# A change to a kernel

A Trainium2 kernel in raw Bass. Each change is traced through the code before it is run; then its result is given, and at the end why.

## The inputs

From the reference program:

~~~python
kernel_name = 'mk_adj_resnorm_d2_adj_r2_b9aadf'
_drawn_inputs = setup_inputs
def setup_inputs(seed: int=0):
    np.random.seed(seed)
    _w = jnp.asarray
    def _rec_inputs():
        import jax
        import jax.numpy as jnp
        _gk = jax.random.key(seed)
        x = 7.22e-05 + 1 * jax.random.normal(jax.random.fold_in(_gk, 1), (16, 512, 256), jnp.float32)
        _a = jax.random.bernoulli(jax.random.fold_in(_gk, 2), 0.00390625, (16, 512, 512))
        _a = jnp.logical_or(_a, jnp.swapaxes(_a, -1, -2))
        _a = jnp.logical_or(_a, jnp.eye(512, dtype=bool))
        _af = _a.astype(jnp.float32)
        _af = _af * jax.random.uniform(jax.random.fold_in(_gk, 3), (16, 512, 512), jnp.float32, 0.05, 1)
        adj = _af
        return (x, adj)
    x, adj = _rec_inputs()
    def _L0_gnn_setup():
        import jax, jax.numpy as jnp
        import numpy as np
        key = jax.random.key(seed)
        k1, k2, k3 = jax.random.split(key, 3)
        B, N, F, D = (8, 1024, 256, 256)
        x = jax.random.normal(k1, (B, N, F), dtype=jnp.float32)
        a = jax.random.uniform(k2, (B, N, N), dtype=jnp.float32)
        kernel = jax.random.normal(k3, (F, D), dtype=jnp.float32) * (1.0 / np.sqrt(F))
        return {'x': x, 'a': a, 'kernel': kernel}
    _L0_gnn_all = _L0_gnn_setup()
    _L0_gnn_in = {k: v for k, v in _L0_gnn_all.items() if k in ('kernel',)}
    del _L0_gnn_all
    def _L1_gnn_setup():
        import jax, jax.numpy as jnp
        import numpy as np
        B, N, D = (8, 1024, 256)
        key = jax.random.key(seed)
        ks = jax.random.split(key, 8)
        scale = 0.5 / np.sqrt(D)
        x = jax.random.normal(ks[0], (B, N, D), dtype=jnp.float32)
        adj = jax.random.uniform(ks[1], (B, N, N), dtype=jnp.float32)
        Wq_w = jax.random.normal(ks[2], (D, D), dtype=jnp.float32) * scale
        Wk_w = jax.random.normal(ks[3], (D, D), dtype=jnp.float32) * scale
        Wv_w = jax.random.normal(ks[4], (D, D), dtype=jnp.float32) * scale
        Wq_b = jnp.zeros((D,), dtype=jnp.float32)
        Wk_b = jnp.zeros((D,), dtype=jnp.float32)
        Wv_b = jnp.zeros((D,), dtype=jnp.float32)
        return {'x': x, 'adj': adj, 'Wq_w': Wq_w, 'Wq_b': Wq_b, 'Wk_w': Wk_w, 'Wk_b': Wk_b, 'Wv_w': Wv_w, 'Wv_b': Wv_b}
    _L1_gnn_all = _L1_gnn_setup()
    _L1_gnn_in = {k: v for k, v in _L1_gnn_all.items() if k in ('Wq_w', 'Wq_b', 'Wk_w', 'Wk_b', 'Wv_w', 'Wv_b')}
    del _L1_gnn_all
    return {'x': x, 'adj': adj, 'L0_gnn_kernel': _L0_gnn_in['kernel'], 'L1_gnn_Wq_w': _L1_gnn_in['Wq_w'], 'L1_gnn_Wq_b': _L1_gnn_in['Wq_b'], 'L1_gnn_Wk_w': _L1_gnn_in['Wk_w'], 'L1_gnn_Wk_b': _L1_gnn_in['Wk_b'], 'L1_gnn_Wv_w': _L1_gnn_in['Wv_w'], 'L1_gnn_Wv_b': _L1_gnn_in['Wv_b']}
def setup_inputs(seed=0):
    import zlib
    import numpy as np
    out = dict(_drawn_inputs(seed))
    spreads = {'L1_gnn_Wq_b': (0.0, 0.1), 'L1_gnn_Wk_b': (0.0, 0.1), 'L1_gnn_Wv_b': (0.0, 0.1)}
    factors = {}
    for name, (base, spread) in spreads.items():
        noise = np.random.default_rng([zlib.crc32(name.encode()), seed]).standard_normal(out[name].shape)
        drawn = base * np.exp(spread * noise) if base else spread * noise
        out[name] = jnp.asarray(drawn.astype(out[name].dtype))
    for name, factor in factors.items():
        out[name] = (out[name] * factor).astype(out[name].dtype)
    return out
~~~

## The kernel

This version passes the check below. Parts that the changes do not touch are left out, as marked.

~~~python
import concourse.bass as bass
from concourse import mybir
from contextlib import ExitStack
P = 128
GRAPHS = 16
NODES = 512
FEATURES = 256
BLOCKS = NODES // P
CHUNKS = FEATURES // P
HALF = NODES // 2
VCOLS = FEATURES + 2
BANK = 512
EPS = 1e-5
COPIES = 64
RING = 3
def build(nc, x, adj_t, w0, wq_bq, wk, wv_t, bq_rep, bk_rep, bv_rep, identity, out):
    f32, f32r = mybir.dt.float32, mybir.dt.float32r
    ALU, ACT, AX = mybir.AluOpType, mybir.ActivationFunctionType, mybir.AxisListType
    with ExitStack() as ctx:
        def sbuf(name, shape, dtype=f32):
            return ctx.enter_context(nc.sbuf_tensor(name, shape, dtype))
        def sem(name):
            return ctx.enter_context(nc.semaphore(name))
        adj = sbuf("adj", [P, RING, BLOCKS, NODES])
        xin = sbuf("xin", [P, 2, BLOCKS, FEATURES])
# ... lines 26 to 32 left out
        x1 = sbuf("x1", [P, BLOCKS, FEATURES])
        x1b = sbuf("x1b", [P, BLOCKS, FEATURES])
        x1t_h = sbuf("x1t_h", [P, CHUNKS, NODES], f32r)
        x1t_l = sbuf("x1t_l", [P, CHUNKS, NODES], f32r)
        y_h = sbuf("y_h", [P, CHUNKS, NODES], f32r)
        y_l = sbuf("y_l", [P, CHUNKS, NODES], f32r)
# ... lines 39 to 48 left out
        wqk_h = sbuf("wqk_h", [P, CHUNKS, FEATURES], f32r)
# ... lines 50 to 57 left out
        x_sum = sbuf("x_sum", [P, BLOCKS])
        neg_half = sbuf("neg_half", [P, BLOCKS])
        stats1 = sbuf("stats1", [P, BLOCKS, 6])
        mv1 = sbuf("mv1", [P, BLOCKS, 2])
        var1 = sbuf("var1", [P, BLOCKS])
        rstd1 = sbuf("rstd1", [P, BLOCKS])
        mrstd1 = sbuf("mrstd1", [P, BLOCKS])
        shift1 = sbuf("shift1", [P, BLOCKS])
# ... lines 66 to 76 left out
        y_bias = sbuf("y_bias", [P, CHUNKS])
        bqbk = sbuf("bqbk", [P, 1])
        psum = ctx.enter_context(nc.psum_tensor("psum", [P, 8, BANK], f32))
        Y_BANK = [4, 5]
        V_BANK = [6, 7, 2, 3]
        S_BANK = [4, 5, 0, 1]
        O_BANK = [2, 3]
        Q_BANK = [4, 5, 6, 7]
        X1T_BANK = [2, 3]
        T_BANK = [0, 1]
        FOLD_BANK = [4, 5]
        BIAS_BANK = 6
# ... lines 89 to 107 left out
        o_mm, r_out = sem("o_mm"), sem("r_out")
        xsum_out = sem("xsum_out")
        mv1_out, var1_out = sem("mv1_out"), sem("var1_out")
        rstd1_out, mrstd1_out = sem("rstd1_out"), sem("mrstd1_out")
        shift1_out, x1_out, x1_out_act = sem("shift1_out"), sem("x1_out"), sem("x1_out_act")
        x1b_out = sem("x1b_out")
        x1t_mm, x1th_out, x1tl_out = sem("x1t_mm"), sem("x1th_out"), sem("x1tl_out")
        y_mm, yh_out, yl_out = sem("y_mm"), sem("yh_out"), sem("yl_out")
        v_mm, vh_out, vl_out = sem("v_mm"), sem("vh_out"), sem("vl_out")
        c_out = sem("c_out")
        s_mm, exp_out = sem("s_mm"), sem("exp_out")
        wgt_out, wgth_out, wgtl_out = sem("wgt_out"), sem("wgth_out"), sem("wgtl_out")
        q_mm, rsum_out, u_out = sem("q_mm"), sem("rsum_out"), sem("u_out")
        mv2_out, var2_out, rstd2_out, shift2_out = sem("mv2_out"), sem("var2_out"), sem("rstd2_out"), sem("shift2_out")
        norm_out, norm_out_dve = sem("norm_out"), sem("norm_out_dve")
        def reach(engine, semaphore, m, each, nth):
            if m * each + nth > 0:
                engine.wait_ge(semaphore, m * each + nth)
        def reach_dma(engine, by_turn, m, earlier=0):
            value = 16 * (m // len(by_turn) + 1 - earlier)
            if value > 0:
                engine.wait_ge(by_turn[m % len(by_turn)], value)
        def exists(m):
            return 0 <= m < GRAPHS
        def is_first(m):
# ... lines 133 to 138 stand in the diff
        def graph(dram, m):
            return dram[bass.ds(m, 1), :, :].rearrange("g p n -> (g p) n")
        def passes(high, low, moving_high, moving_low):
            return ((high, moving_high), (high, moving_low), (low, moving_high))
        def low_last(high, low, moving_high, moving_low):
            return ([(high, mv, c) for c in range(CHUNKS) for mv in (moving_high, moving_low)]
                    + [(low, moving_high, c) for c in range(CHUNKS)])
        block = ctx.enter_context(nc.Block())
        @block.sync
        def _(sp):
            def load_x(m):
                sp.dma_start(xin[:, m % 2].rearrange("p k f -> p (k f)"), graph(x, m)).then_inc(x_in[m % 2], 16)
            def store_last(part, blocks):
                cols = slice(blocks[0] * FEATURES, (blocks[-1] + 1) * FEATURES)
                sp.dma_start(out[GRAPHS - 1, :, cols],
                             yout[:, (GRAPHS - 1) % 2, blocks[0]:blocks[-1] + 1, :].rearrange("p k f -> p (k f)")
# ... lines 155 to 171 left out
            def turn(m):
                if exists(m) and exists(m + 2):
# ... lines 174 to 176 left out
                    reach(sp, r_out, m, 2, 2)
                    if is_first(m):
                        sp.wait_ge(xsum_out, 1)
                    load_x(m + 2)
                if exists(m - 1):
                    if is_last(m - 1):
# ... lines 183 to 189 left out
                if is_last(m):
# ... lines 191 to 198 left out
        def _(pe):
            def fold_weights():
                pe.wait_ge(wk_in, 16)
                pe.wait_ge(wq_in, 16)
                for c in range(CHUNKS):
                    for o in range(CHUNKS):
                        last = nc.tensor.matmul(psum[:, FOLD_BANK[c], 0:VCOLS], wk_f[:, o, c * P:(c + 1) * P],
                                                wq_f[:, o, :], start=(o == 0), stop=(o == CHUNKS - 1))
                last.then_inc(fold_mm, 1)
            def fold_biases():
                pe.wait_ge(bk_in, 16)
                pe.wait_ge(bqr_in, 16)
                for c in range(CHUNKS):
                    for o in range(CHUNKS):
                        nc.tensor.matmul(psum[:, BIAS_BANK, c * COPIES:(c + 1) * COPIES], wq_f[:, o, c * P:(c + 1) * P],
                                         bkr[:, o, :], start=(o == 0), stop=(o == CHUNKS - 1))
                for o in range(CHUNKS):
                    last = nc.tensor.matmul(psum[:, BIAS_BANK, CHUNKS * COPIES:(CHUNKS + 1) * COPIES], bqr[:, o, :],
                                            bkr[:, o, :], start=(o == 0), stop=(o == CHUNKS - 1))
                last.then_inc(bias_mm, 1)
# ... lines 219 to 230 stand in the diff
                add_high(1, 0)
                for c in range(CHUNKS):
                    reach(pe, x1tl_out, m, 2, c + 1)
                    last = add_low(0, c)
                last.then_inc(y_mm, 1)
                add_high(1, 1)
                for c in range(CHUNKS):
                    last = add_low(1, c)
                last.then_inc(y_mm, 1)
            def make_v(m):
# ... lines 241 to 246 stand in the diff
                    if k % 2:
                        last.then_inc(v_mm, 1)
            def make_scores(m):
                reach(pe, yh_out, m, 2, 2)
                reach(pe, yl_out, m, 2, 2)
                for k in range(BLOCKS):
                    if k == 2 and exists(m + 1):
                        reach(pe, tl_out, m + 1, 2, 2)
                    rows = slice(k * P, (k + 1) * P)
                    for n, (st, mv, c) in enumerate(low_last(y_h, y_l, x1t_h, x1t_l)):
                        last = nc.tensor.matmul(psum[:, S_BANK[k], :], st[:, c, rows], mv[:, c, :],
                                                start=(n == 0), stop=(n == 3 * CHUNKS - 1))
                    last.then_inc(s_mm, 1)
            def add_to_t(f, k):
                cols = slice(f * P, (f + 1) * P)
                for n, (st, mv) in enumerate(passes(x_h, x_l, adj_h, adj_l)):
                    last = nc.tensor.matmul(psum[:, T_BANK[f], :], st[:, k, cols], mv[:, k, :],
                                            start=(k == 0 and n == 0), stop=(k == BLOCKS - 1 and n == 2))
                return last
            def make_first_t():
                for k in range(BLOCKS):
# ... lines 268 to 271 left out
                    for f in range(CHUNKS):
                        last = add_to_t(f, k)
                        if k == BLOCKS - 1:
                            last.then_inc(t_mm, 1)
            def make_t(m, f):
                if f == 0:
                    reach(pe, xh_out, m, 1, 0)
                    if m == 1:
                        pe.wait_ge(x1l_out, 1)
                    else:
                        reach(pe, xl_out, m, 1, -1)
                    reach(pe, exp_out, m - 2, 4, 4)
                for k in range(BLOCKS):
                    if f == 0:
                        reach(pe, adjh_out, m, 4, k + 1)
                        if m == 1:
                            pe.wait_ge(adj1l_out, k + 1)
                        else:
                            reach(pe, adjl_out, m - 2, 4, k + 1)
                    last = add_to_t(f, k)
                last.then_inc(t_mm, 1)
            def make_o(m):
# ... lines 294 to 300 stand in the diff
                        for n, (st, mv, c) in enumerate(low_last(t_h, t_l, w0_h, w0_l)):
                            last = nc.tensor.matmul(psum[:, O_BANK[half], k * FEATURES:(k + 1) * FEATURES],
                                                    st[:, c, rows], mv[:, c, :],
                                                    start=(n == 0), stop=(n == 3 * CHUNKS - 1))
                    last.then_inc(o_mm, 1)
            def make_attention(m, queries, keys=range(BLOCKS)):
                if queries[0] == 0:
                    reach(pe, vh_out, m, 2, 2)
                    reach(pe, vl_out, m, 2, 2)
                    reach(pe, exp_out, m, 4, 2)
                for k in keys:
                    if queries[0] == 0:
                        reach(pe, wgth_out, m, 4, k + 1)
                        reach(pe, wgtl_out, m, 4, k + 1)
                    for q in queries:
                        for n, (st, mv) in enumerate(passes(wgt_h, wgt_l, v_h, v_l)):
                            last = nc.tensor.matmul(psum[:, Q_BANK[q], 0:VCOLS], st[:, k, q * P:(q + 1) * P], mv[:, k, :],
                                                    start=(k == 0 and n == 0), stop=(k == BLOCKS - 1 and n == 2))
# ... lines 319 to 324 stand in the diff
                        if c == 0 and k % 2:
                            reach(pe, x1_out_act, m, 2, half + 1)
                        last = nc.tensor.transpose(psum[:, X1T_BANK[c], k * P:(k + 1) * P],
                                                   x1[:, k, c * P:(c + 1) * P], ident[:, :])
                    if half == 1:
                        last.then_inc(x1t_mm, 1)
            def keep_warm(products):
                for _ in range(products):
                    nc.tensor.matmul(psum[:, WARM_BANK, 0:HALF], warm[:, 0:P], warm[:, :], start=True, stop=True)
            pe.wait_ge(warm_set, 1)
            keep_warm(19)
            pe.wait_ge(x0h_out, 1)
            keep_warm(4)
            pe.wait_ge(adjh_out, 1)
            keep_warm(2)
            def turn(m):
                if exists(m):
                    if is_first(m):
                        pe.wait_ge(wqkh_out, 1)
                        pe.wait_ge(wqkl_out, 1)
                        pe.wait_ge(wvc_out, 1)
                    make_y(m)
                    if is_first(m):
# ... lines 348 to 371 stand in the diff
                    make_t(m + 2, 0)
                if is_first(m + 1):
                    make_t(m + 2, 1)
                    pe.wait_ge(id_in, 16)
# ... lines 376 to 390 stand in the diff
            flat = lambda t: t[:, :, :].rearrange("p a b -> p (a b)")
            for k in range(BLOCKS):
                act.dma_start(xin[:, 0, k, :], x[0, :, k * FEATURES:(k + 1) * FEATURES]).then_inc(x0_in[k], 16)
            nc.scalar.preload_act_table(ACT.Exp)
            def split_x(m):
                reach_dma(act, x_in, m, earlier=(m + 1) % 2)
                nc.scalar.activation(x_h[:, :, :], xin[:, m % 2], ACT.Copy).then_inc(xh_out, 1)
            def split_adj(m, k):
                reach_dma(act, adj_in[k], m)
                nc.scalar.activation(adj_h[:, k, :], adj[:, m % RING, k, :], ACT.Copy).then_inc(adjh_out, 1)
            def split_t(m, f):
                reach(act, t_mm, m, 2, f + 1)
                nc.scalar.activation(t_h[:, f, :], psum[:, T_BANK[f], :], ACT.Copy).then_inc(th_out, 1)
            def sum_x(m, blocks=range(BLOCKS)):
                for k in blocks:
                    last = nc.scalar.activation(x_abs[:, k, :], xin[:, m % 2, k, :], ACT.Abs,
                                                accum_out=x_sum[:, k:k + 1])
                if k == BLOCKS - 1:
                    last.then_inc(xsum_out, 1)
            for k in range(BLOCKS):
                split_adj(0, k)
                act.wait_ge(x0_in[k], 16)
                nc.scalar.activation(x_h[:, k], xin[:, 0, k], ACT.Copy).then_inc(x0h_out, 1)
            def normalise(m, pair):
# ... lines 415 to 417 left out
                for k in (2 * pair, 2 * pair + 1):
                    last = nc.scalar.activation(yout[:, m % 2, k, :], u[:, k, :], ACT.Identity,
                                                bias=shift2[:, k:k + 1], scale=rstd2[:, k:k + 1])
                last.then_inc(norm_out, 1)
            def scale_x1(m, half):
                k = 2 * half + 1
                reach(act, shift1_out, m, 2, half + 1)
                nc.scalar.activation(x1[:, k, :], r[:, k, :], ACT.Identity, bias=shift1[:, k:k + 1],
                                     scale=mrstd1[:, k:k + 1]).then_inc(x1_out_act, 1)
            def turn(m):
                now, after, later = exists(m), exists(m + 1), exists(m + 2)
# ... lines 429 to 432 left out
                if after:
                    split_t(m + 1, 1)
                if is_first(m + 1):
# ... lines 436 to 438 left out
                    act.wait_ge(fold_mm, 1)
                    nc.scalar.activation(wqk_h[:, :, :], psum[:, FOLD_BANK[0]:FOLD_BANK[0] + 2, 0:FEATURES],
                                         ACT.Copy).then_inc(wqkh_out, 1)
                    sum_x(m + 1, (2, 3))
                    act.wait_ge(wv_in, 16)
                    nc.scalar.activation(wv_h[:, :, 0:FEATURES], wv_f[:, :, :], ACT.Copy).then_inc(wvh_out, 1)
                if now:
                    if later:
                        split_adj(m + 2, 0)
                        split_adj(m + 2, 1)
                    if is_first(m):
# ... lines 450 to 456 stand in the diff
                        split_x(m + 2)
                    for pair in range(2):
                        reach(act, v_mm, m, 2, pair + 1)
                        b = V_BANK[2 * pair]
                        nc.scalar.activation(v_h[:, 2 * pair:2 * pair + 2, 0:FEATURES], psum[:, b:b + 2, 0:FEATURES],
                                             ACT.Copy).then_inc(vh_out, 1)
                def split_weights(k):
                    reach(act, wgt_out, m, 4, k + 1)
                    nc.scalar.activation(wgt_h[:, k, :], wgt[:, k, :], ACT.Copy).then_inc(wgth_out, 1)
                if now:
                    reach(act, c_out, m, 1, 1)
                    for k in range(BLOCKS):
# ... lines 469 to 474 stand in the diff
                    if later:
                        split_adj(m + 2, 3)
# ... lines 477 to 483 stand in the diff
                    split_t(m + 2, 0)
                if after:
                    for c in range(CHUNKS):
                        reach(act, x1t_mm, m + 1, 2, c + 1)
                        nc.scalar.activation(x1t_h[:, c, :], psum[:, X1T_BANK[c], :], ACT.Copy).then_inc(x1th_out, 1)
                if later and not is_first(m + 2):
                    sum_x(m + 2)
                if is_last(m):
                    normalise(m, 0)
            each_turn(turn)
        @block.vector
        def _(dve):
            as32 = lambda ap: ap.bitcast(f32)
            nc.vector.memset(as32(warm[:, :]), 0.0).then_inc(warm_set, 1)
            nc.vector.memset(neg_half[:, :], -0.5).then_inc(const_set, 1)
            nc.vector.memset(as32(v_h[:, :, FEATURES:FEATURES + 1]), 1.0)
            nc.vector.memset(as32(v_h[:, :, FEATURES + 1:VCOLS]), 0.0)
            nc.vector.memset(as32(v_l[:, :, FEATURES:VCOLS]), 0.0)
            nc.vector.memset(as32(wv_h[:, :, FEATURES + 1:VCOLS]), 0.0)
            nc.vector.memset(as32(wv_l[:, :, FEATURES + 1:VCOLS]), 0.0)
            def split_t(m, f):
                reach(dve, th_out, m, 2, f + 1)
                nc.vector.tensor_tensor(t_l[:, f, :], psum[:, T_BANK[f], :], as32(t_h[:, f, :]),
                                        ALU.subtract).then_inc(tl_out, 1)
            def invert_sums(m, queries):
                for q in queries:
                    reach(dve, q_mm, m, 4, q + 1)
                    nc.vector.reciprocal(rsum[:, q:q + 1], psum[:, Q_BANK[q], FEATURES:FEATURES + 1]).then_inc(rsum_out, 1)
            def add_attention(m, queries):
                if queries[0] == 0:
                    reach(dve, x1b_out, m, 1, 1)
                for q in queries:
                    reach(dve, rsum_out, m, 4, q + 1)
                    nc.vector.scalar_tensor_tensor(u[:, q, :], psum[:, Q_BANK[q], 0:FEATURES], rsum[:, q:q + 1],
                                                   x1b[:, q, :], ALU.mult, ALU.add).then_inc(u_out, 1)
            def sum_statistics(m, queries):
                for q in queries:
                    reach(dve, u_out, m, 4, q + 1)
                    nc.vector.bn_stats(stats2[:, q, :], u[:, q, :])
            def find_variances(m, pairs):
                dve.drain()
                for pair in pairs:
                    for q in (2 * pair, 2 * pair + 1):
                        last = nc.vector.bn_aggr(mv2[:, q, :], stats2[:, q, :])
                    last.then_inc(mv2_out, 1)
                for pair in pairs:
                    blocks = slice(2 * pair, 2 * pair + 2)
                    reach(dve, mv2_out, m, 2, pair + 1)
                    nc.vector.tensor_scalar(var2[:, blocks], mv2[:, blocks, 1], EPS, None, ALU.add).then_inc(var2_out, 1)
            def find_shift(m, pair):
                blocks = slice(2 * pair, 2 * pair + 2)
# ... lines 535 to 540 stand in the diff
                if exists(m - 1) and is_last(m - 1):
                    invert_sums(m - 1, (2, 3))
                    dve.wait_ge(norm_out, 2 * GRAPHS - 2)
                    add_attention(m - 1, (2, 3))
                    find_shift(m - 1, 0)
                    sum_statistics(m - 1, (2, 3))
                    find_variances(m - 1, (1,))
                    reach(dve, rstd2_out, m - 1, 2, 2)
                    reach_dma(dve, stored, m - 3)
                    for k in (2, 3):
                        nc.vector.tensor_scalar(yout[:, (m - 1) % 2, k, :], u[:, k, :], mv2[:, k, 0:1],
                                                rstd2[:, k:k + 1], ALU.subtract, ALU.mult).then_inc(norm_out_dve, 1)
                if is_first(m + 2):
                    for k in range(BLOCKS):
                        dve.wait_ge(adjh_out, k + 1)
                        nc.vector.tensor_tensor(adj_l[:, k, :], adj[:, 0, k, :], as32(adj_h[:, k, :]),
                                                ALU.subtract).then_inc(adj0l_out, 1)
                if after:
                    split_t(m + 1, 1)
                if is_first(m + 1):
                    reach(dve, xh_out, m + 2, 1, 0)
                    nc.vector.tensor_tensor(x_l[:, :, :], xin[:, 1], as32(x_h[:, :, :]),
                                            ALU.subtract).then_inc(x1l_out, 1)
                    for k in range(BLOCKS):
                        reach(dve, adjh_out, m + 2, 4, k + 1)
                        nc.vector.tensor_tensor(adj_l[:, k, :], adj[:, 1, k, :], as32(adj_h[:, k, :]),
                                                ALU.subtract).then_inc(adj1l_out, 1)
                for fo in range(CHUNKS):
                    if finish:
# ... lines 570 to 577 stand in the diff
                    for pair in range(2):
                        reach(dve, vh_out, m, 2, pair + 1)
                        b = V_BANK[2 * pair]
                        if pair == 1:
                            for p, col in ((0, V_BANK[0]), (1, V_BANK[2])):
                                last = nc.vector.tensor_scalar(c_key[:, 2 * p:2 * p + 2], psum[:, col:col + 2, FEATURES],
                                                               bqbk[:, 0:1], None, ALU.add)
                            last.then_inc(c_out, 1)
# ... lines 586 to 591 stand in the diff
                def split_weights(k):
                    reach(dve, wgth_out, m, 4, k + 1)
                    nc.vector.tensor_tensor(wgt_l[:, k, :], wgt[:, k, :], as32(wgt_h[:, k, :]),
                                            ALU.subtract).then_inc(wgtl_out, 1)
                if now:
                    for k in range(BLOCKS):
                        reach(dve, exp_out, m, 4, k + 1)
                        nc.vector.tensor_tensor(wgt[:, k, :], wgt[:, k, :], adj[:, m % RING, k, :],
                                                ALU.mult).then_inc(wgt_out, 1)
# ... lines 601 to 636 stand in the diff
                    add_attention(m, (0, 1))
                elif now:
                    reach(dve, norm_out, m - 1, 2, 2)
                    invert_sums(m, range(BLOCKS))
                    add_attention(m, range(BLOCKS))
                if is_first(m + 1):
                    dve.wait_ge(wqkh_out, 1)
                    nc.vector.tensor_tensor(wqk_l[:, :, :], psum[:, FOLD_BANK[0]:FOLD_BANK[0] + 2, 0:FEATURES],
                                            as32(wqk_h[:, :, :]), ALU.subtract).then_inc(wqkl_out, 1)
                    nc.vector.tensor_copy(wv_h[:, :, FEATURES],
                                          psum[:, FOLD_BANK[0]:FOLD_BANK[0] + 2, FEATURES]).then_inc(wvch_out, 1)
                    dve.wait_ge(wvch_out, 1)
                    nc.vector.tensor_tensor(wv_l[:, :, FEATURES], psum[:, FOLD_BANK[0]:FOLD_BANK[0] + 2, FEATURES],
                                            as32(wv_h[:, :, FEATURES]), ALU.subtract).then_inc(wvc_out, 1)
                elif later:
                    split_t(m + 2, 0)
                if after:
                    for c in range(CHUNKS):
                        reach(dve, x1th_out, m + 1, 2, c + 1)
                        nc.vector.tensor_tensor(x1t_l[:, c, :], psum[:, X1T_BANK[c], :], as32(x1t_h[:, c, :]),
                                                ALU.subtract).then_inc(x1tl_out, 1)
                if is_first(m + 1):
                    dve.wait_ge(bias_mm, 1)
                    nc.vector.tensor_copy(bqbk[:, :], psum[:, BIAS_BANK, CHUNKS * COPIES:CHUNKS * COPIES + 1])
                    nc.vector.tensor_copy(y_bias[:, :], psum[:, BIAS_BANK, 0:CHUNKS * COPIES:COPIES]).then_inc(bias_out, 1)
                    dve.wait_ge(wvh_out, 1)
                    nc.vector.tensor_tensor(wv_l[:, :, 0:FEATURES], wv_f[:, :, :], as32(wv_h[:, :, 0:FEATURES]),
                                            ALU.subtract).then_inc(wvl_out, 1)
                    split_t(m + 2, 0)
                if is_last(m):
                    sum_statistics(m, (0, 1))
                    find_variances(m, (0,))
            each_turn(turn)
        @block.gpsimd
        def _(pool):
            flat = lambda t: t[:, :, :].rearrange("p a b -> p (a b)")
            as32 = lambda ap: ap.bitcast(f32)
            def split_x(m):
                reach(pool, xh_out, m, 1, 0)
                nc.gpsimd.tensor_tensor(x_l[:, :, :], xin[:, m % 2], as32(x_h[:, :, :]),
                                        ALU.subtract).then_inc(xl_out, 1)
            def split_adj(m, blocks):
                for k in blocks:
                    reach(pool, adjh_out, m, 4, k + 1)
                    nc.gpsimd.tensor_tensor(adj_l[:, k, :], adj[:, m % RING, k, :], as32(adj_h[:, k, :]),
                                            ALU.subtract).then_inc(adjl_out, 1)
            def find_deviation(m, pair):
                blocks = slice(2 * pair, 2 * pair + 2)
                reach(pool, var2_out, m, 2, pair + 1)
                nc.gpsimd.tensor_tensor(rstd2[:, blocks], var2[:, blocks], neg_half[:, blocks],
                                        ALU.pow).then_inc(rstd2_out, 1)
            def find_first_deviation(m, half):
                blocks = slice(2 * half, 2 * half + 2)
                reach(pool, var1_out, m, 2, half + 1)
                nc.gpsimd.tensor_tensor(rstd1[:, blocks], var1[:, blocks], neg_half[:, blocks],
                                        ALU.pow).then_inc(rstd1_out, 1)
            for k in range(BLOCKS):
                pool.wait_ge(x0h_out, k + 1)
                nc.gpsimd.tensor_tensor(x_l[:, k], xin[:, 0, k], as32(x_h[:, k]), ALU.subtract).then_inc(x0l_out, 1)
            pool.wait_ge(w0h_out, 1)
            nc.gpsimd.tensor_tensor(flat(w0_l), flat(w0_f), as32(flat(w0_h)), ALU.subtract).then_inc(w0l_out, 1)
            pool.wait_ge(const_set, 1)
            def turn(m):
                if exists(m):
                    if is_first(m):
                        pool.wait_ge(bv_in, 16)
                    reach(pool, x1_out, m, 2, 2)
                    reach(pool, x1_out_act, m, 2, 2)
                    reach(pool, u_out, m - 1, 4, 4)
                    nc.gpsimd.tensor_tensor(x1b[:, :, :], x1[:, :, :],
                                            bv[:, :].unsqueeze(1).to_broadcast([P, BLOCKS, FEATURES]),
                                            ALU.add).then_inc(x1b_out, 1)
# ... lines 709 to 714 stand in the diff
                    find_deviation(m - 1, 1)
# ... lines 716 to 722 stand in the diff
                    find_deviation(m, 0)
            each_turn(turn)
def kernel(x, adj, L0_gnn_kernel, L1_gnn_Wq_w, L1_gnn_Wq_b, L1_gnn_Wk_w, L1_gnn_Wk_b, L1_gnn_Wv_w, L1_gnn_Wv_b):
    import numpy as np
    import concourse.bacc as bacc
    from concourse import mybir as mb
    from concourse.bass_utils import run_bass_kernel_spmd
    def by_partition(a):
        a = np.asarray(a)
        *lead, rows, n = a.shape
        a = a.reshape(*lead, rows // P, P, n)
        return np.ascontiguousarray(np.moveaxis(a, -3, -2).reshape(*lead, P, rows // P * n))
# ... lines 735 to 756 left out
~~~

## The check

Each version is built for the chip and then run in the instruction-level simulator with its race detector on. The run must end, and the outputs must be finite and agree with the reference within bounds. A version can fail by a data race, a semaphore race, a deadlock, NaN or inf, wrong values, a read of memory that it has not written, or a refusal by the build. The simulator fills memory that was never written with NaN and refuses most reads of bytes that still belong to an earlier tile.

## Change 1, to the kernel above

~~~diff
--- before.py
+++ after.py
@@ -133,6 +133,8 @@
             return m == 0
         def is_last(m):
             return m == GRAPHS - 1
+        def y_bank(m):
+            return T_BANK if is_last(m) else Y_BANK
         def each_turn(turn):
             for m in range(-2, GRAPHS + 1):
                 turn(m)
@@ -219,12 +221,15 @@
             def make_y(m):
                 def add_high(fo, c):
                     for w in (wqk_h, wqk_l):
-                        nc.tensor.matmul(psum[:, Y_BANK[fo], :], w[:, c, fo * P:(fo + 1) * P], x1t_h[:, c, :],
+                        nc.tensor.matmul(psum[:, y_bank(m)[fo], :], w[:, c, fo * P:(fo + 1) * P], x1t_h[:, c, :],
                                          start=(c == 0 and w is wqk_h), stop=False)
                 def add_low(fo, c):
-                    return nc.tensor.matmul(psum[:, Y_BANK[fo], :], wqk_h[:, c, fo * P:(fo + 1) * P], x1t_l[:, c, :],
+                    return nc.tensor.matmul(psum[:, y_bank(m)[fo], :], wqk_h[:, c, fo * P:(fo + 1) * P], x1t_l[:, c, :],
                                             start=False, stop=(c == CHUNKS - 1))
-                reach(pe, u_out, m - 1, 4, 2)
+                if is_last(m):
+                    reach(pe, exp_out, m - 1, 4, 4)
+                else:
+                    reach(pe, u_out, m - 1, 4, 2)
                 for c in range(CHUNKS):
                     reach(pe, x1th_out, m, 2, c + 1)
                     add_high(0, c)
@@ -241,6 +246,8 @@
                 reach(pe, u_out, m - 1, 4, 4)
                 for k in range(BLOCKS):
                     rows = slice(k * P, (k + 1) * P)
+                    if k == 2 and is_last(m + 1):
+                        reach(pe, r_out, m + 1, 2, 2)
                     for n, (st, mv, c) in enumerate(low_last(x1t_h, x1t_l, wv_h, wv_l)):
                         last = nc.tensor.matmul(psum[:, V_BANK[k], 0:VCOLS], st[:, c, rows], mv[:, c, 0:VCOLS],
                                                 start=(n == 0), stop=(n == 3 * CHUNKS - 1))
@@ -294,7 +301,10 @@
                 for f in range(CHUNKS):
                     reach(pe, th_out, m, 2, f + 1)
                     reach(pe, tl_out, m, 2, f + 1)
-                reach(pe, vl_out, m - 1, 2, 2)
+                if is_last(m):
+                    reach(pe, x1tl_out, m - 1, 2, 2)
+                else:
+                    reach(pe, vl_out, m - 1, 2, 2)
                 for half in range(2):
                     for k in range(2):
                         rows = slice((2 * half + k) * P, (2 * half + k + 1) * P)
@@ -319,6 +329,8 @@
                         if k == BLOCKS - 1:
                             last.then_inc(q_mm, 1)
             def make_x1t(m, half):
+                if is_last(m):
+                    reach(pe, vl_out, m - 1, 2, 2)
                 reach(pe, x1_out, m, 2, half + 1)
                 for c in range(CHUNKS):
                     for k in (2 * half, 2 * half + 1):
@@ -348,24 +360,27 @@
                         pe.wait_ge(bias_out, 1)
                         pe.wait_ge(wvh_out, 1)
                         pe.wait_ge(wvl_out, 1)
+                    if is_last(m + 1):
+                        make_o(m + 1)
                     make_v(m)
                     make_scores(m)
-                if exists(m + 1):
+                if exists(m + 1) and not is_last(m + 1):
                     if is_first(m + 1):
                         fold_weights()
                         pe.wait_ge(w0h_out, 1)
                         pe.wait_ge(w0l_out, 1)
                     make_o(m + 1)
-                if is_last(m):
+                if is_last(m + 1):
+                    make_x1t(m + 1, 0)
+                    make_x1t(m + 1, 1)
+                if is_last(m) or is_last(m + 1):
                     make_attention(m, range(BLOCKS), (0, 1))
                     make_attention(m, (0, 1), (2, 3))
                     make_attention(m, (2,), (2, 3))
                     make_attention(m, (3,), (2, 3))
                 elif exists(m):
-                    for q in range(3):
+                    for q in range(BLOCKS):
                         make_attention(m, (q,))
-                    if exists(m + 2):
-                        make_attention(m, (3,))
                 if is_first(m + 2):
                     make_first_t()
                 elif exists(m + 2):
@@ -376,15 +391,10 @@
                     make_x1t(m + 1, 0)
                     make_x1t(m + 1, 1)
                     fold_biases()
-                elif exists(m + 1):
+                elif exists(m + 2):
                     make_x1t(m + 1, 0)
-                    if not exists(m + 2):
-                        make_attention(m, (3,), (0,))
                     make_x1t(m + 1, 1)
-                    if exists(m + 2):
-                        make_t(m + 2, 1)
-                    else:
-                        make_attention(m, (3,), range(1, BLOCKS))
+                    make_t(m + 2, 1)
             each_turn(turn)
         @block.scalar
         def _(act):
@@ -450,7 +460,7 @@
                         act.wait_ge(bias_out, 1)
                     for fo in range(CHUNKS):
                         reach(act, y_mm, m, 2, fo + 1)
-                        nc.scalar.activation(y_h[:, fo, :], psum[:, Y_BANK[fo], :], ACT.Identity,
+                        nc.scalar.activation(y_h[:, fo, :], psum[:, y_bank(m)[fo], :], ACT.Identity,
                                              bias=y_bias[:, fo:fo + 1]).then_inc(yh_out, 1)
                     if later:
                         split_adj(m + 2, 2)
@@ -469,6 +479,8 @@
                         reach(act, s_mm, m, 4, k + 1)
                         nc.scalar.activation(wgt[:, k, :], psum[:, S_BANK[k], :], ACT.Exp,
                                              bias=c_key[:, k:k + 1]).then_inc(exp_out, 1)
+                        if is_last(m + 1) and k < 2:
+                            scale_x1(m + 1, k)
                         if k:
                             split_weights(k - 1)
                     split_weights(BLOCKS - 1)
@@ -477,7 +489,7 @@
                 if exists(m - 1) and not is_last(m - 1):
                     normalise(m - 1, 0)
                     normalise(m - 1, 1)
-                if after:
+                if later:
                     scale_x1(m + 1, 0)
                     scale_x1(m + 1, 1)
                 if later:
@@ -535,6 +547,37 @@
                 reach(dve, rstd2_out, m, 2, pair + 1)
                 nc.vector.scalar_tensor_tensor(shift2[:, blocks], mv2[:, blocks, 0], -1.0, rstd2[:, blocks],
                                                ALU.mult, ALU.mult).then_inc(shift2_out, 1)
+            def add_input(m):
+                for half in range(2):
+                    blocks = slice(2 * half, 2 * half + 2)
+                    reach(dve, o_mm, m, 2, half + 1)
+                    nc.vector.scalar_tensor_tensor(r[:, blocks, :].rearrange("p k f -> p (k f)"),
+                                                   psum[:, O_BANK[half], :], 0.0,
+                                                   xin[:, (m) % 2, blocks, :].rearrange("p k f -> p (k f)"),
+                                                   ALU.max, ALU.add).then_inc(r_out, 1)
+                    reach(dve, r_out, m, 2, half + 1)
+                    for k in (2 * half, 2 * half + 1):
+                        nc.vector.bn_stats(stats1[:, k, :], r[:, k, :])
+                    dve.drain()
+                    for k in (2 * half, 2 * half + 1):
+                        last = nc.vector.bn_aggr(mv1[:, k, :], stats1[:, k, :])
+                    last.then_inc(mv1_out, 1)
+                    reach(dve, mv1_out, m, 2, half + 1)
+                    nc.vector.tensor_scalar(var1[:, blocks], mv1[:, blocks, 1], EPS, None, ALU.add).then_inc(var1_out, 1)
+            def normalise_first(m):
+                reach(dve, xsum_out, m, 1, 1)
+                reach(dve, x1b_out, m - 1, 1, 1)
+                for half in range(2):
+                    blocks = slice(2 * half, 2 * half + 2)
+                    reach(dve, rstd1_out, m, 2, half + 1)
+                    nc.vector.scalar_tensor_tensor(mrstd1[:, blocks], x_sum[:, blocks], 0.0, rstd1[:, blocks],
+                                                   ALU.is_gt, ALU.mult).then_inc(mrstd1_out, 1)
+                    reach(dve, mrstd1_out, m, 2, half + 1)
+                    k = 2 * half
+                    nc.vector.scalar_tensor_tensor(shift1[:, k + 1:k + 2], mv1[:, k + 1, 0:1], -1.0,
+                                                   mrstd1[:, k + 1:k + 2], ALU.mult, ALU.mult).then_inc(shift1_out, 1)
+                    nc.vector.tensor_scalar(x1[:, k, :], r[:, k, :], mv1[:, k, 0:1], mrstd1[:, k:k + 1],
+                                            ALU.subtract, ALU.mult).then_inc(x1_out, 1)
             def turn(m):
                 now, after, later = exists(m), exists(m + 1), exists(m + 2)
                 finish = exists(m - 1) and not is_last(m - 1)
@@ -570,8 +613,10 @@
                         sum_statistics(m - 1, (2 * fo, 2 * fo + 1))
                     if now:
                         reach(dve, yh_out, m, 2, fo + 1)
-                        nc.vector.scalar_tensor_tensor(y_l[:, fo, :], psum[:, Y_BANK[fo], :], y_bias[:, fo:fo + 1],
+                        nc.vector.scalar_tensor_tensor(y_l[:, fo, :], psum[:, y_bank(m)[fo], :], y_bias[:, fo:fo + 1],
                                                        as32(y_h[:, fo, :]), ALU.add, ALU.subtract).then_inc(yl_out, 1)
+                if is_last(m + 1):
+                    add_input(m + 1)
                 if finish:
                     find_variances(m - 1, (0, 1))
                 if now:
@@ -586,6 +631,8 @@
                         nc.vector.tensor_tensor(v_l[:, 2 * pair:2 * pair + 2, 0:FEATURES], psum[:, b:b + 2, 0:FEATURES],
                                                 as32(v_h[:, 2 * pair:2 * pair + 2, 0:FEATURES]),
                                                 ALU.subtract).then_inc(vl_out, 1)
+                if is_last(m + 1):
+                    normalise_first(m + 1)
                 if finish:
                     find_shift(m - 1, 0)
                     find_shift(m - 1, 1)
@@ -601,36 +648,9 @@
                         if k:
                             split_weights(k - 1)
                     split_weights(BLOCKS - 1)
-                if after:
-                    for half in range(2):
-                        blocks = slice(2 * half, 2 * half + 2)
-                        reach(dve, o_mm, m + 1, 2, half + 1)
-                        nc.vector.scalar_tensor_tensor(r[:, blocks, :].rearrange("p k f -> p (k f)"),
-                                                       psum[:, O_BANK[half], :], 0.0,
-                                                       xin[:, (m + 1) % 2, blocks, :].rearrange("p k f -> p (k f)"),
-                                                       ALU.max, ALU.add).then_inc(r_out, 1)
-                        reach(dve, r_out, m + 1, 2, half + 1)
-                        for k in (2 * half, 2 * half + 1):
-                            nc.vector.bn_stats(stats1[:, k, :], r[:, k, :])
-                        dve.drain()
-                        for k in (2 * half, 2 * half + 1):
-                            last = nc.vector.bn_aggr(mv1[:, k, :], stats1[:, k, :])
-                        last.then_inc(mv1_out, 1)
-                        reach(dve, mv1_out, m + 1, 2, half + 1)
-                        nc.vector.tensor_scalar(var1[:, blocks], mv1[:, blocks, 1], EPS, None, ALU.add).then_inc(var1_out, 1)
-                    reach(dve, xsum_out, m + 1, 1, 1)
-                    reach(dve, x1b_out, m, 1, 1)
-                    for half in range(2):
-                        blocks = slice(2 * half, 2 * half + 2)
-                        reach(dve, rstd1_out, m + 1, 2, half + 1)
-                        nc.vector.scalar_tensor_tensor(mrstd1[:, blocks], x_sum[:, blocks], 0.0, rstd1[:, blocks],
-                                                       ALU.is_gt, ALU.mult).then_inc(mrstd1_out, 1)
-                        reach(dve, mrstd1_out, m + 1, 2, half + 1)
-                        k = 2 * half
-                        nc.vector.scalar_tensor_tensor(shift1[:, k + 1:k + 2], mv1[:, k + 1, 0:1], -1.0,
-                                                       mrstd1[:, k + 1:k + 2], ALU.mult, ALU.mult).then_inc(shift1_out, 1)
-                        nc.vector.tensor_scalar(x1[:, k, :], r[:, k, :], mv1[:, k, 0:1], mrstd1[:, k:k + 1],
-                                                ALU.subtract, ALU.mult).then_inc(x1_out, 1)
+                if later:
+                    add_input(m + 1)
+                    normalise_first(m + 1)
                 if is_last(m):
                     dve.wait_ge(norm_out, 2 * GRAPHS - 3)
                     invert_sums(m, (0, 1))
@@ -709,6 +729,9 @@
                 loads = exists(m) and exists(m + 2)
                 if loads:
                     split_adj(m + 2, (0, 1, 2))
+                if is_last(m + 1):
+                    find_first_deviation(m + 1, 0)
+                    find_first_deviation(m + 1, 1)
                 if exists(m - 1):
                     if not is_last(m - 1):
                         find_deviation(m - 1, 0)
@@ -716,7 +739,7 @@
                 if loads:
                     split_x(m + 2)
                     split_adj(m + 2, (3,))
-                if exists(m + 1):
+                if exists(m + 2):
                     find_first_deviation(m + 1, 0)
                     find_first_deviation(m + 1, 1)
                 if is_last(m):
~~~

### Trace

1. The hunks in order.
   - `y_bank(m)`: graph 15 gets `T_BANK` (0, 1), all others `Y_BANK` (4, 5).
   - `make_y`: bank choice; graph 15 waits for `exp_out` of graph 14 instead of `u_out`.
   - `make_v`: at `k == 2` in turn 14, a wait on `r_out` of graph 15.
   - `make_o`: graph 15 waits for `x1tl_out` instead of `vl_out`.
   - `make_x1t`: graph 15 waits for `vl_out` of graph 14.
   - PE turn: `make_o(15)` and `make_x1t(15, ·)` move ahead inside turn 14; the last `elif` changes from `exists(m + 1)` to `exists(m + 2)`.
   - ACT: `y_bank`; `scale_x1(15, k)` inside the exp loop; `if after:` before `scale_x1` becomes `if later:`.
   - DVE: `add_input` and `normalise_first` are split out, with early calls in turn 14; the old `if after:` becomes `if later:`.
   - Pool: `find_first_deviation(15, ·)` moves earlier; the old `exists(m + 1)` guard becomes `exists(m + 2)`.

2. `y_bank` for graph 15. Banks 0 and 1 last hold scores k = 2 and 3 of graph 14. `reach(pe, exp_out, m - 1, 4, 4)` waits for 60, so all four exps of graph 14 have read them. Later, `make_scores(15)` reuses banks 0 and 1 after `yh_out` and `yl_out` reach 32. Both ACT and DVE read through `y_bank(m)`. The bank change closes.

3. `make_o(15)` in turn 14 writes banks 2 and 3. They last held the transposes of graph 14, read by ACT and then by DVE; `x1tl_out` at 30 covers both reads. Its inputs need `th_out` and `tl_out` at 32. `split_t(15, 0)` is issued at the end of turn 13 and `split_t(15, 1)` at the start of turn 14 on both engines, ahead of anything that needs the new product. No cycle there.

4. `make_v(14)` reuses banks 2 and 3 at `k == 2`. It waits for `r_out` at 32, meaning both halves of `add_input(15)` have read the banks. DVE issues `add_input(15)` after the `y_l` loop and before the `v_l` loop; it needs only `o_mm` at 32, issued by PE before `make_v(14)`. No deadlock. The collision question closes on that wait, provided the count of `r_out` is what the code assumes; step 9 returns to that.

5. `normalise_first(15)` in turn 14 needs `rstd1_out` at 31 and 32. Pool reaches `find_first_deviation(15, ·)` after `x1b(14)`, which waits for `x1_out`, `x1_out_act` and `u_out` of earlier work. ACT runs `scale_x1(15, k)` between exps 0 and 2, and the shifts it needs precede the DVE weight loop. PE then runs `make_x1t(15, ·)` after `make_scores(14)`. The order for the last graphs holds.

6. Now the changed guards, tested at the ends of the loop. `each_turn` runs `for m in range(-2, GRAPHS + 1)`, so the first trip is m = -2. At m = -2, `exists(m + 1)` is `exists(-1)`, false, while `exists(m + 2)` is `exists(0)`, true. At m = 14, `exists(15)` is true and `exists(16)` is false, which is the end the change aims at. Question: does something now run at m = -2 that did not run before?

7. ACT at m = -2. `now, after, later = exists(m), exists(m + 1), exists(m + 2)` gives false, false, true. The new lines `if later: scale_x1(m + 1, 0); scale_x1(m + 1, 1)` therefore call `scale_x1(-1, 0)` and `scale_x1(-1, 1)`. Its wait is `reach(act, shift1_out, m, 2, half + 1)`, with value -2 + 1 = -1 and then 0. `reach` emits a wait only if the value is above 0, so neither call waits. The first call reads `r[:, 1, :]`, `shift1[:, 1:2]` and `mrstd1[:, 1:2]`.

8. Who has written those bytes by then? `shift1` and `mrstd1` are written only in `normalise_first`, and `r` only in `add_input`, both on DVE. DVE in the same turn first runs four `adj_l` subtractions, each behind `dve.wait_ge(adjh_out, k + 1)`. ACT's own splits for `split_adj(0, k)` and `x_h` are what raise those counts, so ACT can move on to `scale_x1(-1, 0)` while DVE is still subtracting. Lines 429 to 432 of ACT are left out, but none of the printed ACT lines between waits for a DVE result at m = -2. `mrstd1` and `shift1` come still later than `r`. The read thus finds memory that no instruction has written.

9. DVE at m = -2. `if later: add_input(m + 1); normalise_first(m + 1)` runs for graph -1. `reach(dve, o_mm, -1, 2, 1)` emits nothing, so the first instruction reads `psum[:, O_BANK[0], :]` before any printed product writes bank 2: `make_o(0)` belongs to turn -1. It also reads `xin[:, (-1) % 2]`, slot 1, without a wait on `x_in[1]`. `reach(dve, r_out, -1, 2, 1)` emits nothing either, so `bn_stats` reads `r` with no semaphore after its write; the Trainium skill's VectorE page warns that the pipeline drain does not make such a read safe. Each call also raises `r_out`, `mv1_out`, `var1_out`, `mrstd1_out`, `shift1_out` and `x1_out` by two, so later waits pass one graph early.

10. Pool at m = -2: `if exists(m + 2): find_first_deviation(m + 1, 0)` waits for `var1_out` at -1, that is not at all, and raises unwritten `var1` to a power. It is unordered with the DVE write of `var1`.

11. PE at m = -2: `is_first(-1)` is false, so `elif exists(m + 2):` runs `make_x1t(-1, 0)`, `make_x1t(-1, 1)` and `make_t(0, 1)`. The transposes read `x1` and `ident` without the `pe.wait_ge(id_in, 16)` that sits in the other branch. `make_t(0, 1)` repeats the second half of `make_first_t` and raises `t_mm` a third time. These come after `make_first_t`.

12. At m = -1, `exists(1)` and `exists(0)` agree, and through m = 13 the old and new guards agree. The defect is confined to m = -2, but it runs on every execution.

13. Weighing. The rearrangement for graph 15 closes. The guards were narrowed at the high end with `exists(m + 2)` and opened at the low end. Unwritten reads occur on the very first turn: ACT of `r`, `shift1` and `mrstd1`, DVE of bank 2, Pool of `var1`. Races on `r`, `var1`, `xin` and `ident`, and the shifted counts, follow from the same cause. The read by `scale_x1(-1, 0)` comes before any conflicting DVE write has run, so the forecast is a read of never-written memory; a race report is the nearest alternative.

Verdict before the run: it reads memory that it has not written, or goes out of bounds (chance of passing: 3 in 100).

### Result

The version read memory that it had not written, or went out of bounds.

~~~text
RuntimeError: Attempt to read data for psum tensor psum (id: 1) accessed memory that's uninitialized
~~~

## Trying a fix

Step 9 found it: the message names `psum`, which `add_input(-1)` reads through `O_BANK[0]` at m = -2, under `if later:`. Steps 7, 10 and 11 name three sibling guards. All four need `exists(m + 1)` besides `exists(m + 2)`.

~~~diff
--- before.py
+++ after.py
@@ -392,5 +392,5 @@
                     make_x1t(m + 1, 1)
                     fold_biases()
-                elif exists(m + 2):
+                elif exists(m + 1) and exists(m + 2):
                     make_x1t(m + 1, 0)
                     make_x1t(m + 1, 1)
@@ -490,5 +490,5 @@
                     normalise(m - 1, 0)
                     normalise(m - 1, 1)
-                if later:
+                if after and later:
                     scale_x1(m + 1, 0)
                     scale_x1(m + 1, 1)
@@ -649,5 +649,5 @@
                             split_weights(k - 1)
                     split_weights(BLOCKS - 1)
-                if later:
+                if after and later:
                     add_input(m + 1)
                     normalise_first(m + 1)
@@ -740,5 +740,5 @@
                     split_x(m + 2)
                     split_adj(m + 2, (3,))
-                if exists(m + 2):
+                if exists(m + 1) and exists(m + 2):
                     find_first_deviation(m + 1, 0)
                     find_first_deviation(m + 1, 1)
~~~

With both conditions the four blocks run for m = -1 to 13 only, so graph -1 vanishes and the counts start at graph 0 again. Turn 14 keeps its early calls for graph 15. The patch adds no wait or increment. The remaining risk is a fault in the rearranged turn 14 that the first stop hid; the printed waits on `r_out`, `x1tl_out`, `vl_out` and `exp_out` appear to cover its bank reuse. Chance of passing: 88 in 100.

The patched version passed the check.

The pass bears out the cause and the printed waits for turn 14, though no hunk was tested alone and nothing was run on a chip. The patch cures the fault and gives up nothing of the change. The forecast's "the four blocks run for m = -1 to 13" is false for PE: at -1 the `is_first(m + 1)` branch runs. An `exists(m)` test inside each helper would serve on ACT, DVE and Pool, but not on PE, whose block at m = -2 also runs `make_t(0, 1)` for a graph that exists.

## Why change 1 failed

A pipelined loop's guard has to be false on a trip where a graph that its block works on does not exist, unless the block's own code handles that trip: `reach` waits only when `m * each + nth > 0`, so for graph -1 nothing holds the reader. Before the change, `if after:` or `exists(m + 1)` supplied that test. A chip would be harmed too: counts such as `r_out` would start two too high, and the Trainium skill's PSUM page says that PSUM keeps what the previous kernel left.

The trace in hindsight. The forecast named the right kind of failure. Steps 6 and 9 decided it. Step 13 is false in taking "The read by `scale_x1(-1, 0)`" for the one that would show: that reads SBUF, while the run stopped on PSUM, and step 9's `add_input(-1)` makes the only PSUM reads that the change adds at m = -2. Step 8 is false in saying that the splits for "`split_adj(0, k)` and `x_h` are what raise those counts": only `split_adj` raises `adjh_out`; the block copies into `x_h` raise `x0h_out`. Step 8 also leaned on left-out ACT lines, and said so. Step 9 is wrong in "Each call": `add_input` raises the first three of its counts and `normalise_first` the other three. Step 9 also passes over the transposes of step 11: `make_x1t(-1, 0)` writes `X1T_BANK`, banks 2 and 3, in the same turn with no wait against DVE's read, though PE issues it only after `make_first_t`. The patched version has none of the graph -1 faults of steps 8 to 11, and its pass supports the early work for graph 15 in steps 2 to 5.

To carry over. When a guard in a software-pipelined loop is changed to drop a trip at one end, evaluate it at the other end too, and check which waits vanish when the graph index is negative.
